# A change to a kernel

A Trainium2 kernel in raw Bass for eight cores. Each change is traced through the code before it is run; then its result is given, and at the end why.

## The inputs

From the reference program:

~~~python
kernel_name = 'mk_prb_d2_jaxref_r8_d1d3a8'
~~~

The reference program's inputs, by name, type and shape, before any split over the cores:

~~~text
L0_attn_x: float32 [4, 1024, 128]
L0_attn_WQ: float32 [128, 128]
L0_attn_WK: float32 [128, 128]
L0_attn_WO: float32 [128, 128]
L0_attn_Winv: float32 [128, 128]
L0_attn_U_b: float32 [128, 64]
L0_attn_V_b: float32 [128, 64]
L0_attn_W_b: float32 [128, 64]
L0_attn_bias_b: float32 [128]
L0_attn_U_t: float32 [128, 64]
L0_attn_V_t: float32 [128, 64]
L0_attn_W_t: float32 [128, 64]
L0_attn_X_t: float32 [128, 64]
L0_attn_bias_t: float32 [128]
L0_attn_alpha_bi: float32 []
L0_attn_alpha_tri: float32 []
L0_ffn_W1: float32 [8, 128, 512]
L0_ffn_b1: float32 [8, 512]
L0_ffn_W2: float32 [8, 256, 128]
L0_ffn_b2: float32 [8, 128]
L0_ffn_Wr: float32 [128, 8]
L0_ffn_br: float32 [8]
L1_attn_c_attn_w: float32 [128, 384]
L1_attn_c_attn_b: float32 [384]
L1_attn_c_proj_w: float32 [128, 128]
L1_attn_c_proj_b: float32 [128]
L1_ffn_w_freq_real: float32 [128, 128]
L1_ffn_w_freq_imag: float32 [128, 128]
L1_ffn_bias: float32 [128]
~~~

## The kernel

This version passes the check below. Parts that the changes do not touch are left out, as marked.

~~~python
from contextlib import ExitStack
import numpy as np
import concourse.bass as bass
from concourse import mybir
F32 = mybir.dt.float32
F32R = mybir.dt.float32r
ALU = mybir.AluOpType
ACT = mybir.ActivationFunctionType
AX = mybir.AxisListType
B, T, D, R = 4, 1024, 128, 64
E, HF = 8, 256
NH, HD = 16, 8
ST = 4
# ... lines 14 to 17 left out
HALVES = N_CORES // B
P = 128
OWN = T // HALVES
NO = OWN // P
NG = OWN // ST
NTL = NO + 1
# ... lines 24 to 31 stand in the diff
SCALE = float(np.float32(1) / np.sqrt(np.float32(HD)))
LN1 = (slice(0, 3), slice(3, NX))
KW = 2 * NG + P
HG = 4
# ... lines 36 to 38 left out
PARTS = ("local", "own", "other")
EARLY = dict(ident=P, Wr=E, br=E, desc=E, flag=1, nflag=1, otherm=1, low=2)
PACK0 = dict(Winv=D, WO=D, WQ=D, WK=D, vb=3 * R, wb=3 * R, ub=2 * R, ut=R, xt=R, bias_b=1, bias_t=1, al_bi=1,
             al_tri=1, al_rows=1, b1=2 * HF // P * E)
PACK1 = dict(wrep=2 * NH * 32, wv=D, wf=2 * D, dft=3 * D, cproj=D, bqk=2 * HG, bv=D)
def columns(pack):
    at, out = 0, {}
    for name, n in pack.items():
        out[name] = slice(at, at + n)
        at += n
    return out, at
class Chain:
    def __init__(self, eng, sem):
        self.eng, self.sem, self.n = eng, sem, 0
    def __call__(self, ins):
        self.n += 1
        ins.then_inc(self.sem, 1)
        self.eng.wait_ge(self.sem, self.n)
# ... lines 57 to 102 left out
DVE_PIECE = PIECE[0, 2]
# ... lines 104 to 117 left out
        self.before = dict.fromkeys("VKANMSPOTYUF", 0)
# ... lines 119 to 123 left out
        return sum(self.before[k] for k in MISC)
# ... lines 125 to 130 left out
def build(nc, a, out):
    with ExitStack() as ctx:
        def sb(name, shape, dt=F32):
            return ctx.enter_context(nc.sbuf_tensor(name, shape, dt))
        def sem(name):
            return ctx.enter_context(nc.semaphore(name))
        banks = ctx.enter_context(nc.psum_tensor("banks", [P, 8, 512], F32))
        bank = [banks[:, i, :] for i in range(8)]
        (early_at, early_n), (pack0_at, pack0_n), (pack1_at, pack1_n) = columns(EARLY), columns(PACK0), columns(PACK1)
        x = sb("x_tok", [P, NX, D])
        early, pack0, pack1 = sb("early", [P, early_n]), sb("pack0", [P, pack0_n]), sb("pack1", [P, pack1_n])
        experts = sb("experts", [P, E, 2 * HF + 2 * D])
        bias2, rcount = sb("bias2", [2, 2 * D]), sb("rcount", [P, TOK])
        e_ = {k: early[:, v] for k, v in early_at.items()}
# ... lines 145 to 150 stand in the diff
        power, warm = sb("power", [P, NX]), sb("warm", [P, 1])
        xst, gsum = sb("xst", [P, NX, D]), sb("gsum", [P, 3, D])
        ones = sb("ones", [P, 512])
        xnT, z, zs = sb("xnT", [P, TOK]), sb("z", [P, TOK]), sb("zs", [P, TOK])
        carry = sb("carry", [P, 2])
        xh, xl = sb("xh", [P, TOK], F32R), sb("xl", [P, TOK], F32R)
        W1s = sb("W1s", [P, 2 * E, 2 * HF], F32R)
        KE = GH * TOK // (2 * HF)
        W1h, W1l = ([W1s[:, (k * KE + e) if e < KE else 2 * KE + k * (E - KE) + e - KE, :] for e in range(E)]
                    for k in range(2))
        LQ, LK, UB, UTb = sb("LQ", [P, 3 * R]), sb("LK", [P, 4 * R]), sb("UB", [P, D]), sb("UTb", [R + E + 1, D])
        woT, bb = sb("woT", [P, D]), sb("bb", [P, 2])
        lg, gt, gs = sb("lg", [P, NTL, E]), sb("gt", [P, 3, NTL, E]), sb("gs", [P, 4, NTL])
        w9 = sb("w9", [P, NTL, E + 1])
        CW = max(hi - lo for lo, hi in CHUNKS) * P
        sa, sB, sc, tc = sb("sa", [P, CW]), sb("sB", [P, CW]), sb("sc", [R, CW]), sb("tc", [R, CW])
        triw = sb("triw", [R + E + 1, TOK])
        UT, b2a, tri, w9T = UTb[0:R, :], UTb[R:, :], triw[0:R, :], triw[R:, :]
        sil, actT = sb("sil", [P, 2, CW]), sb("actT", [P, 2, 2, CW])
        identr = sb("identr", [P, P], F32R)
        xn2, xn2T = sb("xn2", [P, NTL, D]), sb("xn2T", [P, TOK])
        xn2h, xn2l = sb("xn2h", [P, TOK], F32R), sb("xn2l", [P, TOK], F32R)
# ... lines 173 to 177 left out
        mstr, mloc = sb("mstr", [P, OWN]), sb("mloc", [P, P])
        mstr_r, mloc_r = sb("mstr_r", [P, OWN], F32R), sb("mloc_r", [P, P], F32R)
# ... lines 180 to 185 left out
        qs, ks, qm = sb("qs", [P, HG, OWN], F32R), sb("ks", [P, 2, TOK], F32R), sb("qm", [P, 2, PW], F32R)
        kz0 = sb("kz", [P, GH, TOK], F32R)
# ... lines 188 to 192 left out
        free = experts[:, :, :].rearrange("p e n -> p (e n)")
        pT = free[:, 0:8 * 512].rearrange("p (u q) -> p u q", u=8)
        onum = free[:, 8 * 512:9 * 512].rearrange("p (u q) -> p u q", u=2)
        on = free[:, 9 * 512:10 * 512].rearrange("p (t d) -> p t d", t=NO)
# ... lines 197 to 203 stand in the diff
        var_ready, root_ready = sem("var_ready"), sem("root_ready")
        ln_ready, xn_ready, xno_ready, gsum_ready = sem("ln_ready"), sem("xn_ready"), sem("xno_ready"), sem("gsum_ready")
        xT_ps, gT_ps, xT_ready, xl_ready = sem("xT_ps"), sem("gT_ps"), sem("xT_ready"), sem("xl_ready")
        scan_ready, z_ready = sem("scan_ready"), sem("z_ready")
        set1_ps, set1_sb, set2_ps, set2_sb = sem("set1_ps"), sem("set1_sb"), sem("set2_ps"), sem("set2_sb")
        bb_ready, g_ps, g_sb = sem("bb_ready"), sem("g_ps"), sem("g_sb")
        lg_ps, dif_ready, tanh_ready, w9_ready = sem("lg_ps"), sem("dif_ready"), sem("tanh_ready"), sem("w9_ready")
        w9_ps, w9T_ready, lg_used = sem("w9_ps"), sem("w9T_ready"), sem("lg_used")
        r_ps, r_act, r_dve = sem("r_ps"), sem("r_act"), sem("r_dve")
        w1h_ready, w1l_ready, w1l1_ready = sem("w1h_ready"), sem("w1l_ready"), sem("w1l1_ready")
        h_ps, sil_ready, h_used = sem("h_ps"), sem("sil_ready"), sem("h_used")
        y_ps, y_used = sem("y_ps"), sem("y_used")
        xn2_ready, xn2_ps, xn2T_ready, xn2l_ready = sem("xn2_ready"), sem("xn2_ps"), sem("xn2T_ready"), sem("xn2l_ready")
        wreph_ready, wrepl_ready, identr_ready = sem("wreph_ready"), sem("wrepl_ready"), sem("identr_ready")
        m_ps, m_used = sem("m_ps"), {b: sem(f"m_used{b}") for b in FILLS_OF}
        hp_ready = sem("hp_ready")
        qk_ready, k_rows, kz_clear = sem("qk_ready"), [sem(f"k_rows{g}") for g in range(HG)], sem("kz_clear")
        k0_ready = sem("k0_ready")
        a_ps, a_used, n_hi, n_ready, qm_ready = sem("a_ps"), sem("a_used"), sem("n_hi"), sem("n_ready"), sem("qm_ready")
        v_ready, s_ps, p_ready, p_used = sem("v_ready"), sem("s_ps"), sem("p_ready"), sem("p_used")
        on_ready, rd_ready, on_done = sem("on_ready"), sem("rd_ready"), sem("on_done")
        oT_ready, f_ps, out_ready, out_done = sem("oT_ready"), sem("f_ps"), sem("out_ready"), sem("out_done")
        block = ctx.enter_context(nc.Block())
        cols = [slice(lo * P, hi * P) for lo, hi in CHUNKS]
        width = [(hi - lo) * P for lo, hi in CHUNKS]
        def sub(c, t):
            return slice((t - CHUNKS[c][0]) * P, (t - CHUNKS[c][0] + 1) * P)
# ... lines 231 to 237 left out
        def pair(p):
            return slice(p * PW, (p + 1) * PW)
        def misc_full(eng, wk):
            eng.wait_ge(m_ps, wk.fills() + 1)
# ... lines 242 to 252 stand in the diff
                        PIECE[g, m] for m, v in enumerate(PIECES[g]) if v[0] == "K")):
                    sp.wait_ge(*converted(wk.piece()))
                    if g >= KZ:
                        sp.wait_ge(s_ps, (g - KZ + 1) * PAIRS * SETS)
                    n = TOK if g else PIECES[0][1][2]
                    for r in range(GH):
                        rows = slice(32 * r, 32 * r + 32)
                        sp.dma_start(kz[g % KZ][rows, r, 0:n].bitcast(F32),
                                     ks[rows, g % 2, 0:n].bitcast(F32)).then_inc(k_rows[g], 16)
            wk = Walk()
            sp.wait_ge(kz_clear, 1)
            wk.run(layer1, EARLY_STEPS)
            sp.wait_ge(kz_clear, 2)
            wk.run(layer1, GAP_STEPS + STEPS)
            for i in range(2):
                sp.wait_ge(out_ready, i + 1)
                sp.dma_start(out[:, 2 * i:2 * i + 2, :], x[:, 2 * i:2 * i + 2, :]).then_inc(out_done, 16)
            sp.wait_ge(out_done, 2 * 16)
        @block.scalar
# ... lines 272 to 280 stand in the diff
            def xn2T_out(c):
                act.wait_ge(xn2l_ready, c + 1)
                S.activation(xn2T[:, cols[c]], bank[X2B[c]][:, 0:width[c]], ACT.Copy).then_inc(xn2T_ready, 1)
            def high(e):
                act.wait_ge(expert_in[e], 16)
                S.activation(W1h[e], experts[:, e, 0:2 * HF], ACT.Copy).then_inc(w1h_ready, 1)
            def xT_out(c):
                act.wait_ge(xl_ready, c + 1)
                S.activation(xnT[:, cols[c]], bank[6 + c][:, 0:width[c]], ACT.Copy).then_inc(xT_ready, 1)
            def xh_out(c):
                act.wait_ge(xT_ps, c + 1)
                S.activation(xh[:, cols[c]], bank[6 + c][:, 0:width[c]], ACT.Copy).then_inc(xh_ready, 1)
            def layer1(wk, kind, g, i):
                if kind == "K":
# ... lines 295 to 308 left out
                    S.activation(hp[piece % SLOTS][:, 0:n], o, ACT.Identity, scale=(lowq[:, :], e_["low"][:, 1:2])[k],
                                 bias=bl[:, k, g:g + 1]).then_inc(hp_ready if piece == DVE_PIECE else m_used[wk.misc()], 1)
                elif kind == "V":
                    misc_full(act, wk)
                    at = 0
                    for lo, hi in V_SLOTS[i]:
                        n = (hi - lo) * D
                        last = S.activation(vaug[:, lo:hi, :, 0:HD], bank[wk.misc()][:, at:at + n]
                                            .rearrange("p (j h e) -> p j h e", h=NH, e=HD), ACT.Copy)
                        at += n
                    last.then_inc(m_used[wk.misc()], 1)
                elif kind == "S":
# ... lines 321 to 324 left out
                    S.activation(pT[:, n % 8, :], bank[score_bank(n)[0]], ACT.Exp,
                                 bias=e_["otherm"] if PARTS[i // 2] == "other" else 0.0).then_inc(p_ready, 1)
                elif kind == "O":
# ... lines 328 to 330 left out
                    S.activation(onum[:, g % 2, :], bank[OB][:, pair(g % PAIRS)], ACT.Copy).then_inc(on_ready, 1)
                elif kind == "T":
                    normalised[g] = (m_used[wk.misc()], wk.of_bank() + 1)
                elif kind == "U":
                    misc_full(act, wk)
                    S.activation(oT[:, g, :], bank[wk.misc()][:, 0:PW], ACT.Copy).then_inc(m_used[wk.misc()], 1)
            normalised, wk = {}, Walk()
            act.wait_ge(g_chain, 1)
            S.activation(warm[:, :], power[:, 0:1], ACT.Silu)
# ... lines 340 to 353 stand in the diff
                    S.activation(xst[:, t, :], x[:, t, :], ACT.Identity, scale=ln[:, 5, t:t + 1],
                                 bias=ln[:, 6, t:t + 1]).then_inc(xno_ready, 1)
                act.wait_ge(early_in, 16)
                S.activation(identr[:, :], ident, ACT.Copy).then_inc(identr_ready, 1)
            def folded():
                act.wait_ge(set2_ps, 1)
                S.activation(LQ[:, :], bank[6][:, 0:3 * R], ACT.Copy)
                S.activation(LK[:, 0:3 * R], bank[6][:, 3 * R:6 * R], ACT.Copy)
                S.activation(LK[:, 3 * R:4 * R], w["xt"], ACT.Copy)
                S.activation(UB[:, :], bank[6][:, 6 * R:6 * R + D], ACT.Identity, scale=w["al_rows"])
                S.activation(UT, bank[7][0:R, 0:D], ACT.Identity, scale=w["al_tri"][0:R, :])
                S.activation(b2a[0:1, :], bank[7][0:1, D:2 * D], ACT.Copy).then_inc(set2_sb, 1)
            def half_difference():
                act.wait_ge(dif_ready, 1)
                S.activation(gs[:, 3, :], gs[:, 2, :], ACT.Tanh, scale=0.5).then_inc(tanh_ready, 1)
            def routing_out():
                act.wait_ge(small_in, 2 * 16)
                act.wait_ge(w9_ps, 1)
                S.activation(w9T[:, 0:512], bank[6][R:R + E + 1, :], ACT.Copy)
                S.activation(w9T[:, 512:TOK], bank[6][R + 32:R + 32 + E + 1, 0:P], ACT.Copy).then_inc(w9T_ready, 1)
            for c in range(2):
                n = width[c]
                for e in range(E):
# ... lines 377 to 392 stand in the diff
                    if e == R_AT[c]:
                        act.wait_ge(r_ps, c * 5 + 1)
                        if c:
                            act.wait_ge(r_dve, 1)
                        S.activation(sa[:, 0:n], bank[6][:, 0:n], ACT.Copy).then_inc(r_act, 1)
                    if e == R_AT[c] + 1:
                        act.wait_ge(r_ps, c * 5 + 3)
# ... lines 400 to 408 stand in the diff
                        S.activation(wreph[:, :, :, :], wrep, ACT.Copy).then_inc(wreph_ready, 1)
                        act.wait_ge(mask_ready, 1)
                        S.activation(mstr_r[:, :], mstr[:, :], ACT.Copy)
                        S.activation(mloc_r[:, :], mloc[:, :], ACT.Copy).then_inc(identr_ready, 1)
                        S.activation(lowq[:, :], e_["low"][:, 0:1], ACT.Copy, scale=SCALE)
                        S.activation(bl[:, 1, :], w1["bqk"][:, HG:2 * HG], ACT.Identity, scale=e_["low"][:, 1:2])
                        S.activation(bqs[:, :], w1["bqk"][:, 0:HG], ACT.Copy, scale=SCALE).then_inc(identr_ready, 1)
                        act.wait_ge(identr_ready, 3)
                        S.activation(bl[:, 0, :], bqs[:, :], ACT.Identity, scale=e_["low"][:, 0:1]).then_inc(identr_ready, 1)
                    if c == 0 and e == 6:
                        act.wait_ge(g_ps, 1)
                        S.activation(aT[:, :, :], bank[7][:, 0:2 * D].rearrange("p (k n) -> p k n", k=2), ACT.Copy,
                                     scale=1.0 / D).then_inc(g_sb, 1)
                    if c == 1 and e == 0:
                        act.wait_ge(g_ps, 2)
                        S.activation(G[:, :], bank[7][:, 2 * D:3 * D], ACT.Copy).then_inc(g_sb, 1)
# ... lines 425 to 430 left out
            S.activation(ln[:, 4, 0:1], ones[:, 0:1], ACT.Exp)
# ... lines 432 to 436 left out
        def _(pool):
            G_ = nc.gpsimd
            link = Chain(pool, g_chain)
            link(G_.memset(power[:, :], -0.5))
            G_.memset(qm[:, :, :].bitcast(F32), 0.0).then_inc(warm_ready, 1)
            G_.memset(ones[:, :], 1.0)
# ... lines 443 to 445 left out
                pool.wait_ge(var_ready, turn)
                G_.tensor_tensor(ln[:, 2, t], ln[:, 1, t], power[:, t], ALU.pow).then_inc(root_ready, 1)
            def low(e):
                pool.wait_ge(w1h_ready, e + 1)
# ... lines 450 to 469 stand in the diff
                link(G_.memset(mloc[:, :], 0.0))
                G_.affine_select(out=mstr[:, :], in_=mstr[:, :], compare_op=ALU.is_ge, fill=MASK,
                                 base=-(ST - 1), pattern=[[1, OWN]], channel_multiplier=-ST)
                link(G_.affine_select(out=mloc[:, :], in_=mloc[:, :], compare_op=ALU.is_ge, fill=MASK,
# ... lines 474 to 476 left out
                link(last)
# ... lines 478 to 482 left out
            def masks_clear():
                link(G_.memset(mask1[:, :, :], 0.0))
            def masks_global():
                G_.affine_select(out=mask1[:, :, 0:NG], in_=mask1[:, :, 0:NG], compare_op=ALU.is_ge, fill=MASK,
                                 base=-(ST - 1), pattern=[[P, NO], [-ST, NG]], channel_multiplier=1)
                pool.wait_ge(early_in, 16)
                G_.tensor_tensor(mask1[:, :, NG:2 * NG], ones[:, 0:NO * NG].rearrange("p (t k) -> p t k", t=NO),
                                 e_["otherm"].unsqueeze(2).broadcast_to([P, NO, NG]), ALU.mult)
# ... lines 491 to 527 left out
        def _(dve):
            link = Chain(dve, d_chain)
            V = nc.vector
            def variance(t):
                for k in range(t.start, t.stop):
                    last = V.bn_aggr(moments[:, k, :], stats[:, k, :])
                link(last)
                V.tensor_scalar(ln[:, 1, t], moments[:, t, 1], EPS, None, ALU.add).then_inc(var_ready, 1)
            def inverse_sd(t, turn):
# ... lines 537 to 539 left out
                link(V.tensor_tensor(s0, r, r, ALU.mult))
                link(V.scalar_tensor_tensor(out=s0, in0=s0, scalar=-0.5, in1=var, op0=ALU.mult, op1=ALU.mult))
                link(V.scalar_tensor_tensor(out=rstd, in0=s0, scalar=1.5, in1=r, op0=ALU.add, op1=ALU.mult))
                if turn == 2:
                    link(V.scalar_tensor_tensor(out=nmr, in0=mean, scalar=-1.0, in1=rstd, op0=ALU.mult, op1=ALU.mult))
            def normalise(dst, t):
                return V.tensor_scalar(dst[:, t, :], x[:, t, :], moments[:, t, 0:1], ln[:, 5, t:t + 1],
                                       ALU.subtract, ALU.mult)
            def statistics(lo, hi):
                for t in range(lo, hi):
                    last = V.bn_stats(stats[:, t, :], x[:, t, :])
                return last
            def normalise1(c):
                inverse_sd(LN1[c], c + 1)
                dve.sem_inc(ln_ready, 1)
                for t in range(*CHUNKS[c]):
                    last = normalise(xst, t)
                last.then_inc(xn_ready, 1)
            def x_low(c):
                dve.wait_ge(xh_ready, c + 1)
                V.tensor_tensor(xl[:, cols[c]], bank[6 + c][:, 0:width[c]], xh[:, cols[c]].bitcast(F32),
                                ALU.subtract).then_inc(xl_ready, 1)
# ... lines 562 to 576 stand in the diff
                link(V.tensor_tensor(lg[:, :, :], bank[5][:, 3 * D:3 * D + NTL * E].rearrange("p (t e) -> p t e", t=NTL),
                                     e_["br"].unsqueeze(1).broadcast_to(wide), ALU.add))
                dve.sem_inc(lg_used, 1)
                top(lg[:, :, :], gt[:, 0, :, :], gs[:, 0, :], gs[:, 3, :])
            def second_best():
                link(V.scalar_tensor_tensor(out=gt[:, 1, :, :], in0=gt[:, 0, :, :], scalar=-3.0e38, in1=lg[:, :, :],
                                            op0=ALU.mult, op1=ALU.add))
                top(gt[:, 1, :, :], gt[:, 2, :, :], gs[:, 1, :], gs[:, 3, :])
                V.tensor_tensor(gs[:, 2, :], gs[:, 1, :], gs[:, 0, :], ALU.subtract).then_inc(dif_ready, 1)
            wide = [P, NTL, E]
            def top(logits, hot, best, tmp):
                link(V.tensor_reduce(best, logits, AX.X, ALU.max))
                link(V.tensor_tensor(hot, logits, best.unsqueeze(2).broadcast_to(wide), ALU.is_equal))
                link(V.tensor_tensor(hot, hot, e_["desc"].unsqueeze(1).broadcast_to(wide), ALU.mult))
                link(V.tensor_reduce(tmp, hot, AX.X, ALU.max))
                link(V.tensor_tensor(hot, hot, tmp.unsqueeze(2).broadcast_to(wide), ALU.is_equal))
# ... lines 593 to 602 stand in the diff
                V.scalar_tensor_tensor(out=z[:, OWN:TOK], in0=zs[:, OWN:TOK], scalar=carry[:, 1:2],
                                       in1=rcount[:, OWN:TOK], op0=ALU.add, op1=ALU.mult).then_inc(z_ready, 1)
            def routing():
                dve.wait_ge(tanh_ready, 1)
                V.tensor_scalar(gs[:, 0, :], gs[:, 3, :], -0.5, 0.5, ALU.mult, ALU.add)
                link(V.tensor_scalar(gs[:, 1, :], gs[:, 3, :], 0.5, 0.5, ALU.mult, ALU.add))
                V.tensor_tensor(gt[:, 0, :, :], gt[:, 0, :, :], gs[:, 0, :].unsqueeze(2).broadcast_to(wide), ALU.mult)
                link(V.tensor_tensor(gt[:, 2, :, :], gt[:, 2, :, :], gs[:, 1, :].unsqueeze(2).broadcast_to(wide), ALU.mult))
                V.tensor_tensor(w9[:, :, 1:E + 1], gt[:, 0, :, :], gt[:, 2, :, :], ALU.add).then_inc(w9_ready, 1)
            def statistics2(c, lo, hi):
                dve.wait_ge(y_used, c * E + E)
                return statistics(lo, hi)
            def normalise2(c):
                for t in range(*CHUNKS[c]):
                    last = normalise(xn2, t)
                last.then_inc(xn2_ready, 1)
            def tokens_low(c):
                dve.wait_ge(xn2h_ready, c + 1)
                V.tensor_tensor(xn2l[:, cols[c]], bank[X2B[c]][:, 0:width[c]], xn2h[:, cols[c]].bitcast(F32),
                                ALU.subtract).then_inc(xn2l_ready, 1)
            def weigh(c, e):
                k = c * E + e
                dve.wait_ge(w9_ready, 1)
                dve.wait_ge(y_ps, k + 1)
                if k:
                    dve.wait_ge(y_used, k)
                for t in range(*CHUNKS[c]):
                    last = V.scalar_tensor_tensor(out=x[:, t, :], in0=bank[4 + e % 2][:, sub(c, t)],
                                                  scalar=w9[:, t, e + 1:e + 2], in1=x[:, t, :],
                                                  op0=ALU.mult, op1=ALU.add)
                last.then_inc(y_used, 1)
            for c, (lo, hi) in enumerate(CHUNKS):
                n = width[c]
                for e in range(E):
# ... lines 637 to 642 stand in the diff
                                               scalar=b1[:, 2 + j, e:e + 1], in1=sil[:, u % 2, 0:n],
# ... lines 644 to 657 stand in the diff
                        V.tensor_tensor(sB[:, 0:n], sa[:, 0:n], bank[7][:, 0:n], ALU.mult).then_inc(r_dve, 1)
                    if e == R_AT[c] + 1:
                        dve.wait_ge(r_ps, c * 5 + 4)
                        dve.wait_ge(r_act, c * 2 + 2)
                        V.tensor_tensor(tc[:, 0:n], sc[:, 0:n], bank[7][0:R, 0:n], ALU.mult).then_inc(r_dve, 1)
                        dve.wait_ge(r_dve, c * 4 + 2)
                        V.tensor_tensor(tri[:, cols[c]], tc[:, 0:n], bank[7][R:2 * R, 0:n], ALU.mult).then_inc(r_dve, 1)
                    if e == R_AT[c] + 2:
                        dve.wait_ge(r_ps, c * 5 + 5)
                        dve.wait_ge(y_used, c * E + e - 1)
                        V.tensor_tensor(x[:, lo:hi, :], x[:, lo:hi, :],
                                        bank[7][:, 0:n].rearrange("p (t d) -> p t d", d=D), ALU.add).then_inc(r_dve, 1)
                        dve.wait_ge(r_dve, c * 4 + 4)
                    if c * E + e >= 2:
                        weigh(*((c, e - 1) if e else (0, E - 1)))
                    if c and e == 0:
                        statistics2(0, 0, 1)
                    if c and e == 1:
                        link(statistics2(0, 1, CHUNKS[0][1]))
                    if c and e == LN2_AT - 3:
                        variance(slice(*CHUNKS[0]))
# ... lines 679 to 685 left out
            def layer1(wk, kind, g, i):
                if kind == "K" and wk.piece() == DVE_PIECE:
# ... lines 688 to 690 left out
                    for r in range(GH):
                        rows = slice(32 * r, 32 * r + 32)
                        V.scalar_tensor_tensor(out=kz[0][rows, r, lo:hi], in0=bank[wk.misc()][rows, 0:n],
                                                      scalar=w1["bqk"][rows, HG + g:HG + g + 1],
                                                      in1=hp[DVE_PIECE % SLOTS][rows, 0:n].bitcast(F32),
                                                      op0=ALU.add, op1=ALU.subtract).then_inc(k0_ready, 1)
                    dve.wait_ge(k0_ready, GH)
                    dve.sem_inc(m_used[wk.misc()], 1)
                elif kind == "Y":
                    lo, hi = CHUNKS[0] if i == 0 else (CHUNKS[1][0], NO)
                    misc_full(dve, wk)
                    V.tensor_tensor(x[:, lo:hi, :], x[:, lo:hi, :],
                                    bank[wk.misc()][:, 0:(hi - lo) * D].rearrange("p (t d) -> p t d", d=D),
                                    ALU.add).then_inc(m_used[wk.misc()], 1)
# ... lines 705 to 719 left out
                elif kind == "N":
# ... lines 721 to 723 left out
                    V.tensor_scalar(hi, top4, -1.0, None, ALU.mult).then_inc(n_hi, 1)
                    dve.wait_ge(n_hi, g + 1)
                    V.scalar_tensor_tensor(out=lo, in0=top4, scalar=-1.0, in1=hi.bitcast(F32),
                                           op0=ALU.mult, op1=ALU.subtract).then_inc(n_ready, 1)
                elif kind == "M":
# ... lines 729 to 731 left out
                    V.tensor_tensor(qm[:, g % 2, :], bank[wk.misc()][:, 0:PW],
                                    qs[:, g // PAIRS, pair(g % PAIRS)].bitcast(F32), ALU.add).then_inc(qm_ready, 1)
                    dve.wait_ge(qm_ready, g + 1)
                    dve.sem_inc(m_used[wk.misc()], 1)
                elif kind == "T":
# ... lines 737 to 742 left out
                    V.tensor_tensor(on[:, 2 * p:2 * p + 2, heads * GH * HD:(heads + 1) * GH * HD]
                                    .rearrange("p t (r e) -> p t r e", r=GH),
                                    sums[:, :, :, 0:HD], inv.broadcast_to([P, 2, GH, HD]),
                                    ALU.mult).then_inc(m_used[wk.misc()], 1)
                elif kind == "F":
# ... lines 748 to 751 left out
                    V.tensor_tensor(x[:, tiles, :], x[:, tiles, :],
                                    bank[AB[g][0]][:, 0:PW].rearrange("p (t d) -> p t d", d=D),
                                    ALU.add).then_inc(out_ready, 1)
            added, wk = [], Walk()
            wk.run(layer1, EARLY_STEPS)
            link(statistics2(1, *CHUNKS[1]))
            variance(slice(*CHUNKS[1]))
            wk.run(layer1, GAP_STEPS)
            inverse_sd(slice(*CHUNKS[1]), 4)
# ... lines 761 to 764 left out
        def _(pe):
            def mm(o, l, r_, first=True, last=True, **k):
                return pe.matmul(o, l, r_, start=first, stop=last, **k)
            cos, sin, nsin = (w1["dft"][:, k * D:(k + 1) * D] for k in range(3))
            real, imag = (w1["wf"][:, k * D:(k + 1) * D] for k in range(2))
            def transposes1(c):
                pe.wait_ge(xn_ready, c + 1)
                for t in range(*CHUNKS[c]):
                    last = pe.transpose(bank[6 + c][:, sub(c, t)], xst[:, t, :], ident)
                last.then_inc(xT_ps, 1)
            def warm_up(n):
# ... lines 776 to 788 stand in the diff
                    last = mm(bank[5][:, 3 * D + t * E:3 * D + (t + 1) * E], xnT[:, t * P:(t + 1) * P], e_["Wr"])
                last.then_inc(lg_ps, 1)
            def folded():
                pe.wait_ge(xl_ready, 2)
                pe.wait_ge(set1_sb, 1)
                pe.wait_ge(bb_ready, 2)
                mm(bank[6][:, 0:3 * R], w["WQ"], w["vb"])
                mm(bank[6][:, 3 * R:6 * R], w["WK"], w["wb"])
                mm(bank[6][:, 6 * R:6 * R + D], w["ub"], woT[:, :])
                mm(bank[7][0:R, 0:D], w["ut"], woT[:, :])
# ... lines 799 to 806 stand in the diff
                for j in range(2):
                    u = c * 2 * E + 2 * e + j
                    if u >= 2:
                        pe.wait_ge(h_used, u - 1)
# ... lines 811 to 818 stand in the diff
                pe.wait_ge(h_used, c * 2 * E + 2 * e + 2)
                if c * E + e >= 2:
                    pe.wait_ge(y_used, c * E + e - 1)
                for t in range(lo, hi):
                    for j in range(2):
                        last = mm(bank[4 + e % 2][:, sub(c, t)], actT[:, e % 2, j, sub(c, t)],
                                  experts[:, e, 2 * HF + j * D:2 * HF + (j + 1) * D], j == 0, j == 1)
                last.then_inc(y_ps, 1)
            def transposes2(c):
# ... lines 828 to 830 left out
                for t in range(*CHUNKS[c]):
                    last = pe.transpose(bank[X2B[c]][:, sub(c, t)], xn2[:, t, :], ident)
                last.then_inc(xn2_ps, 1)
            def layer1(wk, kind, g, i):
                heads, p = g // PAIRS, g % PAIRS
                tiles = [slice(k * P, (k + 1) * P) for k in range(NO)]
# ... lines 837 to 943 left out
                elif kind == "Y":
                    lo, hi = CHUNKS[0] if i == 0 else (CHUNKS[1][0], NO)
# ... lines 946 to 948 left out
                    for t in range(lo, hi):
                        mm(o[:, tiles[t - lo]], ones[0:2, 0:P], bias2[:, 0:D], t == lo, False, skip_group_check=True)
                        last = mm(o[:, tiles[t - lo]], xn2T[:, tiles[t]], G[:, :], False, True, skip_group_check=True)
                    last.then_inc(m_ps, 1)
                elif kind == "U":
                    pe.wait_ge(*normalised[UNITS - PAIRS + g])
                    for t in range(2):
                        last = pe.transpose(o[:, tiles[t]], on[:, 2 * g + t, :], ident)
# ... lines 957 to 960 left out
                    pe.wait_ge(a_used, 2 * GH * UNITS)
                    for t in range(2):
                        last = mm(bank[AB[g][0]][:, tiles[t]], oT[:, g, tiles[t]], w1["cproj"])
                    last.then_inc(f_ps, 1)
# ... lines 965 to 977 stand in the diff
                            pe.wait_ge(z_ready, 2)
                        else:
                            pe.wait_ge(r_dve, 4)
                            pe.wait_ge(g_sb, 2)
                        mm(bank[6][:, 0:n], LQ[:, 0:2 * R], xc).then_inc(r_ps, 1)
                        mm(bank[7][:, 0:n], LK[:, 0:2 * R], zc).then_inc(r_ps, 1)
                    if e == R_AT[c] + 1:
                        pe.wait_ge(r_act, c * 2 + 1)
                        mm(bank[6][0:R, 0:n], LQ[:, 2 * R:3 * R], xc).then_inc(r_ps, 1)
                        if c == 0:
                            pe.wait_ge(w9_ready, 1)
                            for t in range(NTL):
                                row, at = (R, t * P) if t < 4 else (R + 32, 0)
                                last = mm(bank[6][row:row + E + 1, at:at + P], w9[:, t, :], ident)
                            last.then_inc(w9_ps, 1)
                        pe.wait_ge(r_dve, c * 4 + 1)
                        mm(bank[7][:, 0:n], LK[:, 2 * R:4 * R], zc).then_inc(r_ps, 1)
                    if e == R_AT[c] + 2:
# ... lines 996 to 1001 left out
                            last = mm(bank[7][:, s], triw[:, t * P:(t + 1) * P], UTb[:, :], False, True)
                        last.then_inc(r_ps, 1)
                    if c == 1 and e == QK_AT:
                        pe.wait_ge(r_dve, 8)
# ... lines 1006 to 1020 stand in the diff
                        mm(bank[7][:, 0:D], real, cos, True, False)
                        mm(bank[7][:, 0:D], imag, sin, False, True)
                        mm(bank[7][:, D:2 * D], imag, cos, True, False)
# ... lines 1024 to 1035 left out
def constants(half):
    k = np.arange(P)
    low = np.zeros((P, 2))
    low[:, 0] = k % 32 // HD == 2
    low[:, 1] = k % 32 // HD == 1
    angle = 2.0 * np.pi * ((k[:, None] * k[None, :]) % D) / D
    own = 1.0 / (half * OWN + np.arange(1, OWN + 1))
    other = 1.0 / ((1 - half) * OWN + ST * np.arange(1, NG + 1))
    made = dict(ident=np.eye(P), desc=np.tile(np.arange(E, 0, -1), (P, 1)), flag=np.full((P, 1), half),
                nflag=np.full((P, 1), 1 - half), otherm=np.full((P, 1), 0.0 if half else MASK), low=low,
                dft=np.concatenate([np.cos(angle), np.sin(angle), -np.sin(angle)], 1),
                rcount=np.tile(np.concatenate([own, other]), (P, 1)))
# ... lines 1048 to 1052 left out
def kernel(**inputs):
# ... lines 1054 to 1059 left out
    sp = {n[7:]: v for n, v in a.items() if n.startswith("L1_ffn_")}
# ... lines 1061 to 1066 left out
    pack0 = dict(Winv=l0["Winv"], WO=l0["WO"], WQ=l0["WQ"], WK=l0["WK"],
                 vb=np.concatenate([l0["V_b"], l0["V_b"], l0["V_t"]], 1),
                 wb=np.concatenate([l0["W_b"], l0["W_b"], l0["W_t"]], 1),
                 ub=np.concatenate([l0["U_b"], l0["U_b"]], 1), ut=l0["U_t"], xt=l0["X_t"],
                 bias_b=l0["bias_b"], bias_t=l0["bias_t"], al_bi=rows(l0["alpha_bi"]), al_tri=rows(l0["alpha_tri"]),
                 al_rows=np.concatenate([np.ones((R, 1), np.float32), rows(l0["alpha_bi"])[R:]]),
                 b1=ff["b1"].reshape(E, 2 * HF // P, P).transpose(2, 1, 0))
# ... lines 1074 to 1079 left out
    experts = np.concatenate([ff["W1"], ff["W2"].reshape(E, 2, P, D).transpose(0, 2, 1, 3).reshape(E, P, 2 * D)], 2)
    bias2 = np.stack([np.tile(l1["c_proj_b"], 2), np.tile(sp["bias"], 2)])
    maps = []
    for core in range(N_CORES):
        b, half = divmod(core, HALVES)
# ... lines 1085 to 1100 left out
    for core in range(N_CORES):
        b, half = divmod(core, HALVES)
        y[b, half * OWN:(half + 1) * OWN] = got.results[core]["out_dram"].transpose(1, 0, 2).reshape(OWN, D)
    return y
~~~

## The check

Each version is built for the chip and then run in the instruction-level simulator with its race detector on. The run must end, and the outputs must be finite and agree with the reference within bounds. A version can fail by a data race, a semaphore race, a deadlock, NaN or inf, wrong values, a read of memory that it has not written, or a refusal by the build. The simulator fills memory that was never written with NaN and refuses most reads of bytes that still belong to an earlier tile.

## Change 1, to the kernel above

~~~diff
--- before.py
+++ after.py
@@ -24,8 +24,8 @@
 TOK = NTL * P
 NX = NO + ST
 CHUNKS = ((0, 3), (3, 5))
-R_AT = (3, 2)
-WARM = 24
+R_AT = (4, 2)
+WARM = (23, 2)
 LN2_AT = 5
 QK_AT = E - 1
 X2B = (6, 3)
@@ -145,6 +145,7 @@
         w = {k: pack0[:, v] for k, v in pack0_at.items()}
         w1 = {k: pack1[:, v] for k, v in pack1_at.items()}
         ident = e_["ident"]
+        B1 = pack0_at["b1"].start
         b1 = w["b1"].rearrange("p (k e) -> p k e", e=E)
         stats, ln = sb("stats", [P, NX, 6]), sb("ln", [P, 7, NX])
         moments = sb("moments", [P, NX, 2])
@@ -197,7 +198,7 @@
         oT = free[:, 10 * 512:11 * 512].rearrange("p (k q) -> p k q", k=PAIRS)
         xo_in, xh_ready, xn2h_ready = sem("xo_in"), sem("xh_ready"), sem("xn2h_ready")
         x_in, early_in, pack0_in, pack1_in = sem("x_in"), sem("early_in"), sem("pack0_in"), sem("pack1_in")
-        small_in, rcount_in = sem("small_in"), sem("rcount_in")
+        small_in, rcount_in, b1_in = sem("small_in"), sem("rcount_in"), sem("b1_in")
         expert_in = [sem(f"expert_in{e}") for e in range(E)]
         g_chain, d_chain = sem("g_chain"), sem("d_chain")
         g_const, mask_ready, warm_ready = sem("g_const"), sem("mask_ready"), sem("warm_ready")
@@ -242,11 +243,13 @@
         @block.sync
         def _(sp):
             sp.dma_start(x[:, LN1[0], :], a["x"][:, LN1[0], :]).then_inc(x_in, 16)
-            sp.dma_start(experts[:, 0, :], a["experts"][0]).then_inc(expert_in[0], 16)
             sp.dma_start(x[:, LN1[1], :], a["x"][:, LN1[1], :]).then_inc(xo_in, 16)
-            sp.dma_start(pack0[:, :], a["pack0"]).then_inc(pack0_in, 16)
-            for e in range(1, E):
+            for e in range(E):
                 sp.dma_start(experts[:, e, :], a["experts"][e]).then_inc(expert_in[e], 16)
+                if e == 1:
+                    sp.dma_start(pack0[:, 0:B1], a["pack0"][:, 0:B1]).then_inc(pack0_in, 16)
+                if e == 3:
+                    sp.dma_start(rcount[:, :], a["rcount"]).then_inc(rcount_in, 16)
             sp.dma_start(pack1[:, :], a["pack1"]).then_inc(pack1_in, 16)
             def layer1(wk, kind, g, i):
                 if kind == "K" and wk.piece() == (PIECE[0, 1] if g == 0 else max(
@@ -272,9 +275,9 @@
         def _(act):
             S = nc.scalar
             act.dma_start(early[:, :], a["early"]).then_inc(early_in, 16)
+            act.dma_start(pack0[:, B1:], a["pack0"][:, B1:]).then_inc(b1_in, 16)
             act.dma_start(UTb[R + 1:, :], a["b2"]).then_inc(small_in, 16)
             act.dma_start(bias2[:, :], a["bias2"]).then_inc(small_in, 16)
-            act.dma_start(rcount[:, :], a["rcount"]).then_inc(rcount_in, 16)
             def xn2_out(c):
                 act.wait_ge(xn2_ps, c + 1)
                 S.activation(xn2h[:, cols[c]], bank[X2B[c]][:, 0:width[c]], ACT.Copy).then_inc(xn2h_ready, 1)
@@ -340,14 +343,16 @@
             high(0)
             xh_out(0)
             high(1)
-            act.wait_ge(pack0_in, 16)
-            S.activation(bb[:, 0:1], w["bias_b"], ACT.Identity, scale=w["al_bi"], bias=w["bias_b"]).then_inc(bb_ready, 1)
-            act.wait_ge(set1_ps, 1)
-            S.activation(w["vb"][:, R:2 * R], bank[4][:, 0:R], ACT.Copy)
-            S.activation(w["wb"][:, R:2 * R], bank[4][:, R:2 * R], ACT.Copy)
-            S.activation(woT[:, :], bank[4][:, 2 * R:2 * R + D], ACT.Copy).then_inc(set1_sb, 1)
-            act.wait_ge(bb_ready, 1)
-            S.activation(bb[:, 1:2], w["bias_t"], ACT.Identity, scale=w["al_tri"], bias=bb[:, 0:1]).then_inc(bb_ready, 1)
+            xT_out(0)
+            def weights_out():
+                act.wait_ge(pack0_in, 16)
+                S.activation(bb[:, 0:1], w["bias_b"], ACT.Identity, scale=w["al_bi"], bias=w["bias_b"]).then_inc(bb_ready, 1)
+                act.wait_ge(set1_ps, 1)
+                S.activation(w["vb"][:, R:2 * R], bank[4][:, 0:R], ACT.Copy)
+                S.activation(w["wb"][:, R:2 * R], bank[4][:, R:2 * R], ACT.Copy)
+                S.activation(woT[:, :], bank[4][:, 2 * R:2 * R + D], ACT.Copy).then_inc(set1_sb, 1)
+                act.wait_ge(bb_ready, 1)
+                S.activation(bb[:, 1:2], w["bias_t"], ACT.Identity, scale=w["al_tri"], bias=bb[:, 0:1]).then_inc(bb_ready, 1)
             def others():
                 act.wait_ge(ln_ready, 2)
                 for t in range(NTL, NX):
@@ -377,16 +382,21 @@
                     for j in range(2):
                         u = c * 2 * E + 2 * e + j
                         act.wait_ge(h_ps, u + 1)
+                        if u == 0:
+                            act.wait_ge(b1_in, 16)
                         if u >= 2:
                             act.wait_ge(h_used, u - 1)
                         S.activation(sil[:, u % 2, 0:n], bank[2 * (u % 2)][:, 0:n], ACT.Silu,
                                      bias=b1[:, j, e:e + 1]).then_inc(sil_ready, 1)
-                        if u == 0:
-                            xT_out(0)
                         if u == 1:
                             xh_out(1)
                             xT_out(1)
+                            high(2)
+                        if u == 2:
+                            weights_out()
                     if c == 0 and e == 1:
+                        others()
+                    if c == 0 and e == 2:
                         folded()
                     if c == 0 and e == 2:
                         half_difference()
@@ -400,9 +410,7 @@
                         S.activation(sc[:, 0:n], bank[6][0:R, 0:n], ACT.Copy).then_inc(r_act, 1)
                         if c == 0:
                             routing_out()
-                    if c == 0 and e == 0:
-                        others()
-                    if c == 0 and e + 2 < E:
+                    if c == 0 and 0 < e < E - 2:
                         high(e + 2)
                     if c == 0 and e == E - 1:
                         act.wait_ge(pack1_in, 16)
@@ -450,20 +458,20 @@
                 G_.tensor_tensor(W1l[e], experts[:, e, 0:2 * HF], W1h[e].bitcast(F32),
                                  ALU.subtract).then_inc(w1l_ready, 1)
             root(LN1[0], 1)
-            pool.wait_ge(xn_ready, 1)
             low(0)
             root(LN1[1], 2)
+            low(2)
             pool.wait_ge(xn_ready, 2)
             pool.wait_ge(xno_ready, ST - 1)
             G_.tensor_tensor(gsum[:, 0, :], xst[:, NO, :], xst[:, NO + 1, :], ALU.add)
             link(G_.tensor_tensor(gsum[:, 1, :], xst[:, NO + 2, :], xst[:, NO + 3, :], ALU.add))
             G_.tensor_tensor(gsum[:, 2, :], gsum[:, 0, :], gsum[:, 1, :], ALU.add).then_inc(gsum_ready, 1)
-            low(2)
             low(3)
+            low(4)
             pool.wait_ge(rcount_in, 16)
             pool.wait_ge(scan_ready, 1)
             G_.tensor_tensor(z[:, 0:OWN], zs[:, 0:OWN], rcount[:, 0:OWN], ALU.mult).then_inc(z_ready, 1)
-            for e in range(4, E):
+            for e in range(5, E):
                 low(e)
             def masks_transposed():
                 G_.memset(mstr[:, :], 0.0)
@@ -562,15 +570,15 @@
             dve.wait_ge(x_in, 16)
             link(statistics(*CHUNKS[0]))
             variance(LN1[0])
+            dve.wait_ge(xo_in, 16)
+            statistics(CHUNKS[0][1], NX - 1)
             normalise1(0)
-            dve.wait_ge(xo_in, 16)
-            statistics(CHUNKS[1][0], NX - 2)
+            link(statistics(NX - 1, NX))
+            variance(LN1[1])
             x_low(0)
-            link(statistics(NX - 2, NX))
-            variance(LN1[1])
+            normalise1(1)
             dve.wait_ge(w1h_ready, 2)
             V.tensor_tensor(W1l[1], experts[:, 1, 0:2 * HF], W1h[1].bitcast(F32), ALU.subtract).then_inc(w1l1_ready, 1)
-            normalise1(1)
             def best_one():
                 dve.wait_ge(lg_ps, 2)
                 dve.wait_ge(early_in, 16)
@@ -593,10 +601,11 @@
             def running_sums():
                 dve.wait_ge(gT_ps, 1)
                 dve.wait_ge(g_const, 1)
-                link(V.tensor_tensor_scan(zs[:, OWN:TOK], ones[:, 0:NG], bank[5][:, 0:P], 0.0, ALU.mult, ALU.add))
+                link(V.tensor_tensor_scan(zs[:, OWN:TOK], ones[:, 0:NG], bank[7][:, 3 * D:4 * D], 0.0, ALU.mult, ALU.add))
                 link(V.tensor_tensor(carry[:, 0:1], zs[:, TOK - 1:TOK], e_["flag"], ALU.mult))
                 V.tensor_tensor_scan(zs[:, 0:OWN], ones[:, 0:OWN], xnT[:, 0:OWN], carry[:, 0:1],
                                      ALU.mult, ALU.add).then_inc(scan_ready, 1)
+            def others_mean():
                 dve.wait_ge(scan_ready, 1)
                 link(V.tensor_tensor(carry[:, 1:2], zs[:, OWN - 1:OWN], e_["nflag"], ALU.mult))
                 dve.wait_ge(rcount_in, 16)
@@ -637,6 +646,8 @@
                     for j in range(2):
                         u = c * 2 * E + 2 * e + j
                         dve.wait_ge(sil_ready, u + 1)
+                        if u == 0:
+                            dve.wait_ge(b1_in, 16)
                         if u == 4:
                             dve.wait_ge(y_ps, 1)
                         V.scalar_tensor_tensor(out=actT[:, e % 2, j, 0:n], in0=bank[2 * (u % 2) + 1][:, 0:n],
@@ -644,14 +655,16 @@
                                                op0=ALU.add, op1=ALU.mult).then_inc(h_used, 1)
                         if u == 1:
                             x_low(1)
-                        if u == 1:
+                        if u == 3:
                             best_one()
-                        if u == 3:
+                            second_best()
+                        if u == 5:
+                            routing()
+                            weigh(0, 0)
+                        if u == 7:
                             running_sums()
-                            second_best()
-                    if c == 0 and e == 2:
-                        routing()
-                        weigh(0, 0)
+                        if u == 8:
+                            others_mean()
                     if e == R_AT[c]:
                         dve.wait_ge(r_ps, c * 5 + 2)
                         dve.wait_ge(r_act, c * 2 + 1)
@@ -776,13 +789,15 @@
                 for _ in range(n):
                     mm(bank[3], qm[:, 0, 0:P], qm[:, :, :])
             pe.wait_ge(warm_ready, 1)
-            warm_up(WARM)
+            warm_up(WARM[0])
             pe.wait_ge(early_in, 16)
             transposes1(0)
-            pe.wait_ge(pack0_in, 16)
-            mm(bank[4][:, 0:R], w["Winv"], w["wb"][:, 0:R])
-            mm(bank[4][:, R:2 * R], w["Winv"], w["vb"][:, 0:R])
-            pe.transpose(bank[4][:, 2 * R:2 * R + D], w["WO"], ident).then_inc(set1_ps, 1)
+            warm_up(WARM[1])
+            def inverses():
+                pe.wait_ge(pack0_in, 16)
+                mm(bank[4][:, 0:R], w["Winv"], w["wb"][:, 0:R])
+                mm(bank[4][:, R:2 * R], w["Winv"], w["vb"][:, 0:R])
+                pe.transpose(bank[4][:, 2 * R:2 * R + D], w["WO"], ident).then_inc(set1_ps, 1)
             def logits(c):
                 pe.wait_ge(xT_ready, c + 1)
                 for t in range(*CHUNKS[c]):
@@ -799,8 +814,8 @@
                 mm(bank[7][0:1, D:2 * D], bb[:, 1:2], woT[:, :]).then_inc(set2_ps, 1)
             def others_sum():
                 pe.wait_ge(gsum_ready, 1)
-                pe.wait_ge(lg_used, 1)
-                pe.transpose(bank[5][:, 0:P], gsum[:, 2, :], ident).then_inc(gT_ps, 1)
+                pe.wait_ge(set2_sb, 1)
+                pe.transpose(bank[7][:, 3 * D:4 * D], gsum[:, 2, :], ident).then_inc(gT_ps, 1)
             def hidden(c, e):
                 n = width[c]
                 pe.wait_ge(*((w1l1_ready, 1) if e == 1 else (w1l_ready, e + 1 - (e > 1))))
@@ -811,8 +826,11 @@
                     for half in range(2):
                         o, hcols = bank[2 * (u % 2) + half][:, 0:n], slice(half * HF + j * P, half * HF + (j + 1) * P)
                         mm(o, W1h[e][:, hcols], xh[:, cols[c]], True, False)
-                        mm(o, W1h[e][:, hcols], xl[:, cols[c]], False, False)
-                        last = mm(o, W1l[e][:, hcols], xh[:, cols[c]], False, True)
+                        mm(o, W1l[e][:, hcols], xh[:, cols[c]], False, False)
+                    pe.wait_ge(xl_ready, c + 1)
+                    for half in range(2):
+                        o, hcols = bank[2 * (u % 2) + half][:, 0:n], slice(half * HF + j * P, half * HF + (j + 1) * P)
+                        last = mm(o, W1h[e][:, hcols], xl[:, cols[c]], False, True)
                     last.then_inc(h_ps, 1)
             def down(c, e):
                 lo, hi = CHUNKS[c]
@@ -965,13 +983,15 @@
             values, normalised, turned, wk = [], {}, {}, Walk()
             for c, (lo, hi) in enumerate(CHUNKS):
                 n, xc, zc = width[c], xnT[:, cols[c]], z[:, cols[c]]
-                pe.wait_ge(xl_ready, c + 1)
+                pe.wait_ge(xh_ready, c + 1)
                 for e in range(E):
                     hidden(c, e)
-                    if c == 0 and e < 2:
-                        logits(e)
                     if c == 0 and e == 0:
                         transposes1(1)
+                        inverses()
+                    if c == 0 and e == 1:
+                        logits(0)
+                        logits(1)
                     if e == R_AT[c]:
                         if c == 0:
                             pe.wait_ge(set2_sb, 1)
@@ -1006,15 +1026,15 @@
                         pe.wait_ge(xn2T_ready, 1)
                         pe.wait_ge(wrepl_ready, 1)
                         wk.run(layer1, EARLY_STEPS)
-                    if c == 0 and e == 2:
-                        pe.wait_ge(scan_ready, 1)
                     if c == 0 and e == 1:
                         pe.wait_ge(set1_sb, 1)
+                    if c == 0 and e == 2:
+                        folded()
+                        pe.wait_ge(lg_used, 1)
+                    if c == 0 and e == 3:
+                        others_sum()
                     if e or c:
                         down(*((c, e - 1) if e else (0, E - 1)))
-                    if c == 0 and e == 1:
-                        others_sum()
-                        folded()
                     if c == 0 and e == 6:
                         pe.wait_ge(pack1_in, 16)
                         pe.wait_ge(r_dve, 4)
~~~

### Trace

1. The diff, in order.
 - Constants: `R_AT = (4, 2)`, `WARM = (23, 2)`.
 - `B1` and `b1_in`: pack0 is split into two DMAs.
 - SP: xo, experts, pack0 (first part) and rcount are reordered. ACT: issues the b1 part and no longer issues rcount.
 - ACT: `xT_out(0)` moves ahead of the loop; `weights_out` runs at u == 2, `high(2)` at u == 1, `others` at e == 1, `folded` at e == 2.
 - Pool: the `xn_ready, 1` wait is dropped; `low(2)` comes earlier.
 - DVE: statistics and normalise1 are reordered; `running_sums` is split and reads bank 7, 3D:4D; the routing steps move.
 - PE: `inverses`, `logits`, `folded` and `others_sum` move; `hidden` becomes two half loops with a later `xl_ready` wait; the `scan_ready` wait is dropped.

2. Pack0 split. `b1` is the last entry of PACK0, so `[0:B1]` covers Winv through al_rows and `[B1:]` covers only b1. Does every reader of b1 wait? ACT waits `b1_in, 16` at u == 0 before its first Silu, and DVE waits the same at u == 0 before its scalar_tensor_tensor. One DMA adds 16. `weights_out` and `inverses` both wait `pack0_in, 16`. Covered.

3. rcount moves to the SP queue, still one increment of 16 on `rcount_in`. Pool and `others_mean` both wait for 16. The SP DMAs printed before it carry no waits, so it is issued. Fine.

4. First LN on DVE. CHUNKS is (0,3),(3,5) and NX = 8. `statistics(3, 7)` runs unlinked after `xo_in`, then `normalise1(0)`, then `link(statistics(7, 8))`, then `variance(3:8)`. Are rows 3..6 complete for bn_aggr? VectorE is a strict FIFO queue, and the chain waits on an instruction later than all of them. `normalise1(0)` needs root turn 1 from Pool, which depends on var_ready from `variance(LN1[0])`, issued earlier. Pool then runs `low(0)`, needing w1h_ready 1, which ACT's `high(0)` gives from expert 0. No loop there.

5. Startup on PE and ACT. PE: `transposes1(0)` into bank 6, two warm-up matmuls into bank 3, then `xh_ready, 1`. ACT `xh_out(0)` follows xT_ps 1. DVE `x_low(0)` follows xh_ready 1. ACT `xT_out(0)` follows xl_ready 1. Bank 6 is therefore read by ACT, DVE, ACT in turn, never together. Bank 3 is next written by PE itself at u = 1.

6. First trips for deadlock.
 - e = 0: PE does h_ps 1 and 2, `transposes1(1)`, `inverses`. ACT at u = 1 does `xh_out(1)`, then `xT_out(1)`, which waits for xl_ready 2; DVE gives that in `x_low(1)` after its own u = 1. ACT then runs `high(2)`, so Pool `low(2)` gets w1h_ready 3.
 - e = 1: PE `hidden(0,1)` needs w1l1_ready and h_used 2. ACT at u = 2 runs `weights_out`; set1_ps was issued before `hidden(0,1)`. `logits(1)` needs xT_ready 2, already queued on ACT at u = 1. PE waits `set1_sb` before `down(0,0)` overwrites bank 4.
 - e = 2: `hidden(0,2)` needs w1l_ready 2, that is `low(0)` and `low(2)`; it also needs h_used 4, which DVE issues before `best_one`. The two `logits` calls precede it. Does DVE at u = 4 stall on `y_ps, 1`? `down(0,0)` was issued at e = 1, so it gets it.
 The circle does not close.

7. Banks 5, 6 and 7. `folded` on PE overwrites 6 and 7 after `logits(1)` waited xT_ready 2, so the copies are done. `lg_used` is waited before `down(0,1)` overwrites bank 5. `others_sum` waits `set2_sb` before writing bank 7, so ACT has finished reading it. Removing the `scan_ready` wait leaves bank 7's next PE use at e = 4, R_AT[0], where the printed `z_ready, 2` wait stands; both z producers come after the scan that reads it. Closed.

8. Middle trips. DVE u = 5 `routing` waits tanh_ready; ACT gives it after `folded` at e = 2, with set2_ps issued by PE after `hidden(0,2)`. DVE u = 7 waits gT_ps, issued after `hidden(0,3)`; that needs h_used 6, which precedes `routing`. At u = 8 `others_mean` gives z_ready, and PE has issued `hidden(0,4)` before waiting for it. At e = 6 DVE waits `y_used` 5, and weigh 0..4 have run by e = 5. R_AT + 2 = 6, so r_dve 4 is produced on DVE after r_ps 5, which PE issues earlier in the same trip. These orders hold.

9. `hidden`, u = 0, half = 0. The old group was three products in one bank: `W1h·xh` (start), `W1h·xl`, `W1l·xh` (stop). The new lines are `mm(o, W1h[e][:, hcols], xh[:, cols[c]], True, False)`, then `mm(o, W1h[e][:, hcols], xh[:, cols[c]], False, False)`, then after the xl wait `last = mm(o, W1h[e][:, hcols], xl[:, cols[c]], False, True)`. Is the second one a changed name for the residual? `W1l[e]` is `experts − W1h[e]`, written by Pool and DVE into separate slices of W1s; `W1h[e]` is the rounded weight. So the second product is `W1h·xh` again, and W1l is read nowhere in `hidden`.

10. Its effect. The Trainium skill's PSUM page states that a matmul without the first flag adds where the written bit is set. The first matmul set those bits over the same n columns, and no other start falls in that bank between them (the two halves use banks 2·(u%2) and 2·(u%2)+1). The result is 2·W1h·xh + W1h·xl, about twice the pre-activation instead of W·x. With u = 31 (c = 1, e = 7, j = 1) the same lines run, so every expert and both chunks are affected. Gate and value halves both come out doubled before b1 is added; Silu(gate)·value then changes by a factor near two to four. `weigh` adds that to x, which feeds the second norm and the output. No operand is illegal, and doubled values stay finite.

11. Weighing. The semaphore orders traced give no stall and no unordered access: the riskiest moved bank (7, 3D:4D) is held by `set2_sb` and `z_ready`. The doubled product in `hidden` is certain on every schedule and far beyond a rounding effect. The run should end with finite outputs that disagree with the reference.

Verdict before the run: it gives wrong values (chance of passing: 2 in 100).

### Result

The version passed the check. It also gave the right result on a Trainium2 chip.

## Why change 1 passed

A near version failed with a data race:

~~~text
RaceCondition: Single-core race (core 0)
READ(pack0) without proper synchronization with prior op WRITE(pack0) that updates pack0_in to 16, but this READ only waited on pack0_in >= 0. The prior op is SDMA packets on HWDGE queue of SP (qSPDynamicHW) engines 0,1,2,3,4,5,6,7,8,9,10,11,12,13,14,15 (#4 on engine 0).
Prior Instruction I-56 :  SP DMACopy out=[dt.float32@pack0_set:[[1189, 128], [1, 1189]]] in=[dt.float32@pack0_dram_set:[[1189, 128], [1, 1189]]] queue=qSPDynamicHW mode=Copy oob_is_err=True cce_op=AluOpType.bypass single_packet=False ant_dge_precooked=True  update:S[pack0_in]+=16
[cut]
~~~

From that version to this one:

~~~diff
--- before.py
+++ after.py
@@ -146,4 +146,5 @@
         w1 = {k: pack1[:, v] for k, v in pack1_at.items()}
         ident = e_["ident"]
+        B1 = pack0_at["b1"].start
         b1 = w["b1"].rearrange("p (k e) -> p k e", e=E)
         stats, ln = sb("stats", [P, NX, 6]), sb("ln", [P, 7, NX])
@@ -198,5 +199,5 @@
         xo_in, xh_ready, xn2h_ready = sem("xo_in"), sem("xh_ready"), sem("xn2h_ready")
         x_in, early_in, pack0_in, pack1_in = sem("x_in"), sem("early_in"), sem("pack0_in"), sem("pack1_in")
-        small_in, rcount_in = sem("small_in"), sem("rcount_in")
+        small_in, rcount_in, b1_in = sem("small_in"), sem("rcount_in"), sem("b1_in")
         expert_in = [sem(f"expert_in{e}") for e in range(E)]
         g_chain, d_chain = sem("g_chain"), sem("d_chain")
@@ -247,5 +248,5 @@
                 sp.dma_start(experts[:, e, :], a["experts"][e]).then_inc(expert_in[e], 16)
                 if e == 1:
-                    sp.dma_start(pack0[:, :], a["pack0"]).then_inc(pack0_in, 16)
+                    sp.dma_start(pack0[:, 0:B1], a["pack0"][:, 0:B1]).then_inc(pack0_in, 16)
                 if e == 3:
                     sp.dma_start(rcount[:, :], a["rcount"]).then_inc(rcount_in, 16)
@@ -275,4 +276,5 @@
             S = nc.scalar
             act.dma_start(early[:, :], a["early"]).then_inc(early_in, 16)
+            act.dma_start(pack0[:, B1:], a["pack0"][:, B1:]).then_inc(b1_in, 16)
             act.dma_start(UTb[R + 1:, :], a["b2"]).then_inc(small_in, 16)
             act.dma_start(bias2[:, :], a["bias2"]).then_inc(small_in, 16)
@@ -381,4 +383,6 @@
                         u = c * 2 * E + 2 * e + j
                         act.wait_ge(h_ps, u + 1)
+                        if u == 0:
+                            act.wait_ge(b1_in, 16)
                         if u >= 2:
                             act.wait_ge(h_used, u - 1)
@@ -643,4 +647,6 @@
                         u = c * 2 * E + 2 * e + j
                         dve.wait_ge(sil_ready, u + 1)
+                        if u == 0:
+                            dve.wait_ge(b1_in, 16)
                         if u == 4:
                             dve.wait_ge(y_ps, 1)
~~~

The easiest place to break was the first read of b1. The old ACT code ran `act.wait_ge(pack0_in, 16)` before its expert loop. That wait came before every Silu with `bias=b1[:, j, e:e + 1]`, and `sil_ready` carried the order on to DVE. The change moves it into `weights_out`, called at u == 2 after that step's own Silu, so the Silus of u == 0, 1 and 2 all come before it.

The near version had this move but still loaded all 1189 columns of pack0 under `pack0_in`. Its message shows a READ of pack0 that "only waited on pack0_in >= 0" against that DMA. The reader is cut off. In the printed code only the reads of b1, by ACT's Silu and by DVE from u == 0 on, come before any wait for that DMA, and the repair guards exactly those two.

The passing version loads b1, the last 32 columns, as `pack0[:, B1:]` under `b1_in`. ACT and DVE each run `wait_ge(b1_in, 16)` at u == 0 before the read. The remaining 1157 columns keep `pack0_in`, waited for in `weights_out` and `inverses`. The deciding rule is the skill's DMA page: only the full 16 means that all data landed. The message agrees.

In `hidden`, moving `W1h·xl` last leaves three products in the bank, so the sum is only reordered.

The trace in hindsight. Step 9 went wrong. It gave the second product as `mm(o, W1h[e][:, hcols], xh[:, cols[c]], False, False)` and concluded that W1l is read nowhere. The added line takes `W1l[e]`: it is the removed `last = mm(o, W1l[e][:, hcols], xh[:, cols[c]], False, True)` without the stop, and the xl product now stops the group. The operand name was not compared with the removed line. The `w1l_ready` and `w1l1_ready` waits that stay at the head of `hidden` should have prompted that comparison.

Step 10's doubled pre-activation and step 11's certainty rest on that misreading, and the passing version has no such fault.

Step 2 did close the real risk: it named both `b1_in` waits. It did not say that the old loop was protected by the ACT wait on `pack0_in` that the change moves to u == 2. The count in step 8, y_used 5 at e == 6, holds.

To carry over. When a wait moves into a later helper, list every reader that it covered, slices of a packed tensor included, and check that each still comes after a wait that covers it, its own or an earlier one. When matmuls of an accumulation group are reordered, match the removed and added operands term by term before claiming that one was lost.
